# A change to a kernel

A Trainium2 kernel in Tile for eight cores. Each change is traced through the code before it is run; then its result is given, and at the end why.

## The inputs

From the reference program:

~~~python
kernel_name = 'mk_seq_postln_d1_jaxref_r8_59decb'
_drawn_inputs = setup_float32
def setup_float32(seed: int=0):
    np.random.seed(seed)
    _w = jnp.asarray
    def _L0_attn_setup():
        import jax, jax.numpy as jnp
        import numpy as np
        B, T, D = (2, 256, 512)
        H, KVH = (32, 8)
        HD = D // H
        key = jax.random.key(0)
        ks = jax.random.split(key, 5)
        s = 0.02
        return {'x': jax.random.normal(ks[0], (B, T, D), dtype=jnp.float32), 'Wq': jax.random.normal(ks[1], (D, D), dtype=jnp.float32) * s, 'bq': jnp.zeros((D,), dtype=jnp.float32), 'Wk': jax.random.normal(ks[2], (D, KVH * HD), dtype=jnp.float32) * s, 'bk': jnp.zeros((KVH * HD,), dtype=jnp.float32), 'Wv': jax.random.normal(ks[3], (D, KVH * HD), dtype=jnp.float32) * s, 'bv': jnp.zeros((KVH * HD,), dtype=jnp.float32), 'Wo': jax.random.normal(ks[4], (D, D), dtype=jnp.float32) * s, 'bo': jnp.zeros((D,), dtype=jnp.float32)}
    _L0_attn_in = _L0_attn_setup()
    def _L0_ffn_setup():
        import jax, jax.numpy as jnp
        import numpy as np
        HIDDEN = 512
        INTER = 1376
        def _ternary_quantize(w):
            scale = jnp.mean(jnp.abs(w))
            return jnp.clip(jnp.round(w / scale), -1.0, 1.0) * scale
        key = jax.random.key(0)
        kx, kg, ku, kd = jax.random.split(key, 4)
        x = jax.random.normal(kx, (2, 256, HIDDEN), dtype=jnp.float32)
        w_gate = _ternary_quantize(jax.random.normal(kg, (INTER, HIDDEN), dtype=jnp.float32) * 0.02)
        w_up = _ternary_quantize(jax.random.normal(ku, (INTER, HIDDEN), dtype=jnp.float32) * 0.02)
        w_down = _ternary_quantize(jax.random.normal(kd, (HIDDEN, INTER), dtype=jnp.float32) * 0.02)
        return {'x': x, 'w_gate': w_gate, 'w_up': w_up, 'w_down': w_down}
    _L0_ffn_in = _L0_ffn_setup()
    _d = {'L0_attn_x': _L0_attn_in['x'], 'L0_attn_Wq': _L0_attn_in['Wq'], 'L0_attn_bq': _L0_attn_in['bq'], 'L0_attn_Wk': _L0_attn_in['Wk'], 'L0_attn_bk': _L0_attn_in['bk'], 'L0_attn_Wv': _L0_attn_in['Wv'], 'L0_attn_bv': _L0_attn_in['bv'], 'L0_attn_Wo': _L0_attn_in['Wo'], 'L0_attn_bo': _L0_attn_in['bo'], 'L0_ffn_w_gate': _L0_ffn_in['w_gate'], 'L0_ffn_w_up': _L0_ffn_in['w_up'], 'L0_ffn_w_down': _L0_ffn_in['w_down']}
    _x0 = _d['L0_attn_x']
    _d['L0_attn_x'] = jax.random.normal(jax.random.fold_in(jax.random.key(0), 1), (4, 256, 512), dtype=_x0.dtype)
    del _x0
    return _d
def setup_float32(seed=0):
    import zlib
    import numpy as np
    out = dict(_drawn_inputs(seed))
    spreads = {'L0_attn_bq': (0.0, 0.8),
     'L0_attn_bk': (0.0, 0.8),
     'L0_attn_bv': (0.0, 0.1),
     'L0_attn_bo': (0.0, 0.1)}
    factors = {'L0_attn_Wq': 8.0, 'L0_attn_Wk': 8.0}
    for name, (base, spread) in spreads.items():
        noise = np.random.default_rng([zlib.crc32(name.encode()), seed]).standard_normal(out[name].shape)
        drawn = base * np.exp(spread * noise) if base else spread * noise
        out[name] = jnp.asarray(drawn.astype(out[name].dtype))
    for name, factor in factors.items():
        out[name] = (out[name] * factor).astype(out[name].dtype)
    return out
def setup_inputs():
    return {k: jnp.asarray(v).astype(jnp.bfloat16) for k, v in setup_float32(0).items()}
~~~

## The kernel

This version passes the check below. Lines that stand in the diff are not repeated here, as marked.

~~~python
from concourse import mybir
import concourse.bass as bass
A = mybir.ActivationFunctionType
ALU = mybir.AluOpType
AX = mybir.AxisListType
BF = mybir.dt.bfloat16
F32 = mybir.dt.float32
I16 = mybir.dt.int16
NEG = -1.0e30
EPS = 1e-5
C = 0.5 - 2.0 ** -16
ALL = ("core_a", "core_b", "hbm")
def input_shard_spec():
    return {
        "L0_attn_x": (("core_a", "core_b"), None, None),
        "L0_ffn_w_gate": (ALL, None),
# ... lines 17 to 29 stand in the diff
        def psb(name, dt=F32, shape=(128, 512)):
            return ps.tile(list(shape), dt, name=name, tag="b", bufs=3)
# ... lines 32 to 116 stand in the diff
        every = sb.tile([128, 8, 512], BF, name="every")
# ... lines 118 to 318 stand in the diff
                          in_=every[:].rearrange("p (b s) d -> p b s d", s=2))
~~~

## The check

Each version is built for the chip and then run in the instruction-level simulator with its race detector on. The run must end, and the outputs must be finite and agree with the reference within bounds. A version can fail by a data race, a semaphore race, a deadlock, NaN or inf, wrong values, a read of memory that it has not written, or a refusal by the build. The simulator fills memory that was never written with NaN and refuses most reads of bytes that still belong to an earlier tile. Tile gives a tile its slot at its first write; tiles of one tag take their slots in the order in which the code first writes them, while other ready work may be reordered; a deadlock over slots is found when the kernel is built.

## Change 1, to the kernel above

~~~diff
--- before.py
+++ after.py
@@ -17,13 +17,19 @@
         "L0_ffn_w_up": (ALL, None),
         "L0_ffn_w_down": (ALL, None),
     }
+class InOrder:
+    def __init__(self, tc, eng):
+        self.tc, self.eng = tc, eng
+    def __getattr__(self, name):
+        fn = getattr(self.eng, name)
+        def call(*args, **kw):
+            return self.tc.keep_in_program_order(fn(*args, **kw))
+        return call
 def kernel(tc, ins, outs):
     nc = tc.nc
     x = ins["L0_attn_x"]
     out = outs[0]
-    pid_sp = nc.sync.partition_id()
-    pid_pe = nc.tensor.partition_id()
-    pid_pl = nc.gpsimd.partition_id()
+    sp, pe, act, dve, pool = (InOrder(tc, e) for e in (nc.sync, nc.tensor, nc.scalar, nc.vector, nc.gpsimd))
     with tc.sbuf_pool(name="sb", bufs=1) as sb, tc.psum_pool(name="ps", bufs=1) as ps:
         def psa(name, dt=F32, shape=(128, 512)):
             return ps.tile(list(shape), dt, name=name, tag="a", bufs=3)
@@ -32,85 +38,86 @@
         def psc(name, dt=F32, shape=(128, 512)):
             return ps.tile(list(shape), dt, name=name, tag="c", bufs=2)
         xt = sb.tile([128, 2, 512], BF, name="xt")
-        nc.sync.dma_start(out=xt[:], in_=x[0].rearrange("(t p) d -> p t d", p=128))
+        sp.dma_start(out=xt[:], in_=x[0].rearrange("(t p) d -> p t d", p=128))
         wk = sb.tile([128, 4, 128], BF, name="wk")
-        nc.scalar.dma_start(out=wk[:], in_=ins["L0_attn_Wk"].rearrange("(k p) c -> p k c", p=128))
-        wq = sb.tile([128, 4, 512], BF, name="wq")
-        nc.sync.dma_start(out=wq[:], in_=ins["L0_attn_Wq"].rearrange("(k p) c -> p k c", p=128))
+        act.dma_start(out=wk[:], in_=ins["L0_attn_Wk"].rearrange("(p k) c -> p k c", k=4))
+        wq = sb.tile([128, 2, 2, 512], BF, name="wq")
+        wqv = ins["L0_attn_Wq"].rearrange("(p h k) c -> h p k c", h=2, k=2)
+        sp.dma_start(out=wq[:, 0], in_=wqv[0])
+        sp.dma_start(out=wq[:, 1], in_=wqv[1])
+        wv = sb.tile([128, 4, 128], BF, name="wv")
+        act.dma_start(out=wv[:], in_=ins["L0_attn_Wv"].rearrange("(p k) c -> p k c", k=4))
         brow = sb.tile([1, 1280], BF, name="brow")
-        nc.scalar.dma_start(out=brow[:, 0:512], in_=ins["L0_attn_bq"].rearrange("(o c) -> o c", o=1))
-        nc.scalar.dma_start(out=brow[:, 512:640], in_=ins["L0_attn_bk"].rearrange("(o c) -> o c", o=1))
-        nc.scalar.dma_start(out=brow[:, 640:768], in_=ins["L0_attn_bv"].rearrange("(o c) -> o c", o=1))
-        nc.scalar.dma_start(out=brow[:, 768:1280], in_=ins["L0_attn_bo"].rearrange("(o c) -> o c", o=1))
-        wv = sb.tile([128, 4, 128], BF, name="wv")
-        nc.sync.dma_start(out=wv[:], in_=ins["L0_attn_Wv"].rearrange("(k p) c -> p k c", p=128))
+        def bias(name, lo, n):
+            sp.dma_start(out=brow[:, lo:lo + n], in_=ins[name].rearrange("(o c) -> o c", o=1))
+        bias("L0_attn_bk", 512, 128)
+        bias("L0_attn_bq", 0, 512)
         wgn = sb.tile([128, 2, 512], BF, name="wgn")
         wun = sb.tile([128, 2, 512], BF, name="wun")
         for wn, key in ((wgn, "L0_ffn_w_gate"), (wun, "L0_ffn_w_up")):
-            nc.sync.dma_start(out=wn[:, 0, :], in_=ins[key][0:128, :])
-            nc.sync.dma_start(out=wn[0:44, 1, :], in_=ins[key][128:172, :])
+            sp.dma_start(out=wn[:, 0, :], in_=ins[key][0:128, :])
+            sp.dma_start(out=wn[0:44, 1, :], in_=ins[key][128:172, :])
+        bias("L0_attn_bv", 640, 128)
         wdn = sb.tile([64, 1376], BF, name="wdn")
-        nc.sync.dma_start(out=wdn[:], in_=ins["L0_ffn_w_down"][:, :])
+        sp.dma_start(out=wdn[:], in_=ins["L0_ffn_w_down"][:, :])
         wo = sb.tile([128, 4, 512], BF, name="wo")
         for j in range(4):
-            nc.sync.dma_start(
-                out=wo[:, j, :],
-                in_=ins["L0_attn_Wo"].rearrange("(g j d) c -> j g d c", g=8, j=4)[j],
-            )
+            sp.dma_start(out=wo[:, j, :], in_=ins["L0_attn_Wo"].rearrange("(g j d) c -> j g d c", g=8, j=4)[j])
+        bias("L0_attn_bo", 768, 512)
+        pid_sp = nc.sync.partition_id()
         xq = sb.tile([128, 512], BF, name="xq")
-        nc.sync.dma_start(out=xq[:], in_=x[0].rearrange("(i s) d -> i s d", s=2)[:, bass.ds(pid_sp % 2, 1), :])
+        sp.dma_start(out=xq[:], in_=x[0].rearrange("(i s) d -> i s d", s=2)[:, bass.ds(pid_sp % 2, 1), :])
+        pid_pe = nc.tensor.partition_id()
+        ppe = nc.tensor.snap(pid_pe % 2)
+        pid_pl = nc.gpsimd.partition_id()
+        zz = sb.tile([128, 128], BF, name="zz")
+        dve.memset(zz[:], 0.0)
+        ones = sb.tile([1, 256], BF, name="ones")
+        dve.memset(ones[:], 1.0)
+        warm = sb.tile([128, 1], F32, name="warm")
+        act.activation(out=warm[:], in_=zz[:, 0:1], func=A.Exp)
         ident = sb.tile([128, 128], BF, name="ident")
-        nc.gpsimd.memset(ident[:], 0.0)
-        nc.gpsimd.affine_select(out=ident[:], in_=ident[:], compare_op=ALU.not_equal, fill=1.0,
-                                base=0, pattern=[[-1, 128]], channel_multiplier=1)
-        i32r = sb.tile([32, 4, 32], BF, name="i32r")
-        nc.gpsimd.memset(i32r[:], 0.0)
-        nc.gpsimd.affine_select(out=i32r[:], in_=i32r[:], compare_op=ALU.not_equal, fill=1.0,
-                                base=0, pattern=[[0, 4], [-1, 32]], channel_multiplier=1)
-        strips = sb.tile([32, 2, 192], BF, name="strips")
-        nc.gpsimd.memset(strips[:], 0.0)
-        for p in range(2):
-            nc.gpsimd.affine_select(out=strips[:, p, :], in_=strips[:, p, :], compare_op=ALU.is_ge, fill=NEG,
-                                    base=64 + p, pattern=[[-1, 192]], channel_multiplier=2)
-        strip = sb.tile([32, 1, 192], BF, name="strip")
-        nc.gpsimd.tensor_copy(out=strip[:], in_=strips[:, bass.ds(pid_pl % 2, 1), :])
+        pool.affine_select(out=ident[:], in_=zz[:], compare_op=ALU.not_equal, fill=1.0,
+                           base=0, pattern=[[-1, 128]], channel_multiplier=1)
+        strips = sb.tile([64, 2, 128], BF, name="strips")
+        for s in range(2):
+            pool.affine_select(out=strips[:, s, :], in_=zz[0:64], compare_op=ALU.is_ge, fill=NEG,
+                               base=s, pattern=[[-1, 128]], channel_multiplier=2)
+        strip = sb.tile([64, 1, 128], BF, name="strip")
+        pool.tensor_copy(out=strip[:], in_=strips[:, bass.ds(pid_pl % 2, 1), :])
         sel = sb.tile([32, 2, 128], BF, name="sel")
-        nc.gpsimd.memset(sel[:], -1.0)
-        nc.gpsimd.affine_select(out=sel[:], in_=sel[:], compare_op=ALU.is_ge, fill=0.0,
-                                base=0, pattern=[[-4, 2], [0, 128]], channel_multiplier=1)
-        nc.gpsimd.affine_select(out=sel[:], in_=sel[:], compare_op=ALU.is_ge, fill=0.0,
-                                base=3, pattern=[[4, 2], [0, 128]], channel_multiplier=-1)
+        for s in range(2):
+            pool.affine_select(out=sel[:, s, :], in_=zz[0:32], compare_op=ALU.not_equal, fill=-1.0,
+                               base=-s, pattern=[[0, 128]], channel_multiplier=1)
+        ipat = sb.tile([64, 4, 4, 32], BF, name="ipat")
+        for b in range(2):
+            pool.affine_select(out=ipat[:, b], in_=zz[0:64].rearrange("p (j r) -> p j r", j=4),
+                               compare_op=ALU.not_equal, fill=1.0,
+                               base=-32 * b, pattern=[[0, 4], [-1, 32]], channel_multiplier=1)
         mske = sb.tile([128, 2], F32, name="mske")
-        nc.vector.memset(mske[:, 0:1], 0.0)
-        nc.vector.memset(mske[:, 1:2], 0.25)
+        dve.memset(mske[:, 0:1], 0.0)
+        dve.memset(mske[:, 1:2], 0.25)
         for T in range(4):
-            nc.vector.memset(mske[32 * T:32 * T + 16, 0:1], 0.25)
-            nc.vector.memset(mske[32 * T:32 * T + 16, 1:2], 0.0)
-        ones = sb.tile([1, 256], BF, name="ones")
-        nc.vector.memset(ones[:], 1.0)
-        negc = sb.tile([128, 1], F32, name="negc")
-        nc.vector.memset(negc[:], -C)
+            dve.memset(mske[32 * T:32 * T + 16, 0:1], 0.25)
+            dve.memset(mske[32 * T:32 * T + 16, 1:2], 0.0)
         mhalf = sb.tile([128, 1], F32, name="mhalf")
-        nc.vector.memset(mhalf[:], -0.5)
+        dve.memset(mhalf[:], -0.5)
         ST = sb.tile([128, 4, 2, 2, 128], BF, name="ST")
-        MV = sb.tile([128, 4, 6, 128], BF, name="MV")
-        MP = sb.tile([128, 4, 4, 8], BF, name="MP")
-        nc.vector.memset(MP[:], 0.0)
-        nc.gpsimd.memset(MV[32:64], 0.0)
-        nc.gpsimd.memset(MV[64:128], 0.0)
-        i32b = i32r[:].rearrange("p j r -> p (j r)").unsqueeze(1).broadcast_to([32, 4, 128])
-        for base, lo in ((32, 0), (64, 1)):
-            nc.vector.tensor_copy(out=MV[base:base + 32, :, lo, :], in_=i32b)
-            nc.vector.tensor_copy(out=MV[base:base + 32, :, lo + 4, :], in_=i32b)
-        a0 = strip[:, 0:1, 64:192].broadcast_to([32, 16, 128])
-        a1 = strip[:, 0:1, 0:128].broadcast_to([32, 16, 128])
-        nc.vector.tensor_copy(out=ST[32:64].rearrange("p a b c k -> p (a b c) k"), in_=a0)
-        nc.vector.tensor_copy(out=ST[64:96].rearrange("p a b c k -> p (a b c) k"), in_=a1)
+        MV = sb.tile([128, 4, 4, 128], BF, name="MV")
+        MP = sb.tile([128, 4, 4, 2], BF, name="MP")
+        dve.tensor_copy(out=MV[32:64].rearrange("p t b q -> p (t b) q"),
+                        in_=zz[0:32].unsqueeze(1).broadcast_to([32, 16, 128]))
+        dve.tensor_copy(out=ipat[:, 2:4], in_=ipat[:, 0:2])
+        for T in range(4):
+            dve.tensor_copy(out=MV[64:128, T].rearrange("p b q -> p (b q)"),
+                            in_=ipat[:].rearrange("p b j r -> p (b j r)"))
         for T in range(4):
             for t in range(2):
-                nc.vector.tensor_copy(out=ST[96:128, T, :, t, :], in_=sel[:])
+                dve.tensor_copy(out=ST[32:64, T, :, t, :], in_=sel[:])
+        dve.tensor_copy(out=ST[64:128].rearrange("p a b c k -> p (a b c) k"),
+                        in_=strip[:].broadcast_to([64, 16, 128]))
         vaug = sb.tile([128, 2, 8, 17], BF, name="vaug")
-        nc.vector.memset(vaug[:, :, :, 16:17], 1.0)
+        dve.memset(vaug[:, :, :, 16:17], 1.0)
         gT = sb.tile([128, 4, 8, 172], BF, name="gT")
         uT = sb.tile([128, 4, 8, 172], BF, name="uT")
         dT = sb.tile([128, 8, 11, 64], BF, name="dT")
@@ -118,201 +125,259 @@
         mg = sb.tile([128, 4, 172], BF, name="mg")
         mu = sb.tile([128, 4, 172], BF, name="mu")
         md = sb.tile([128, 11, 64], BF, name="md")
-        nc.vector.memset(md[96:128, 10, :], 0.0)
+        dve.memset(md[96:128, 10, :], 0.0)
+        def dummy(tile, n):
+            for _ in range(n):
+                pe.matmul(tile[:], lhsT=zz[:], rhs=zz[:].unsqueeze(1).broadcast_to([128, 4, 128]), start=True, stop=True)
         with tc.collective(replica_groups=[list(range(8))], sems=4,
                            shared_outs=[gT[:], uT[:], dT[:], every[:]]) as cc:
-            pxt = psc("pxt", BF, (128, 4, 2, 128))
+            wm = psb("wm")
+            dummy(wm, 6)
+            pxa = psc("pxa", BF, (128, 2, 2, 128))
+            pxb = psc("pxb", BF, (128, 2, 2, 128))
+            for k in range(4):
+                for t in range(2):
+                    pe.transpose((pxa if k < 2 else pxb)[:, k % 2, t, :],
+                                 xt[:, t, :].rearrange("p (c k) -> p k c", k=4)[:, k, :], ident[:])
+            xT = sb.tile([128, 4, 256], BF, name="xT")
+            dve.tensor_copy(out=xT[:, 0:2], in_=pxa[:].rearrange("p k t c -> p k (t c)"))
+            act.copy(out=xT[:, 2:4], in_=pxb[:].rearrange("p k t c -> p k (t c)"))
+            pk = psa("pk", F32, (128, 256))
+            for k in range(4):
+                pe.matmul(pk[:], lhsT=wk[:, k, :], rhs=xT[:, k, :], start=(k == 0), stop=False)
+            pe.matmul(pk[:], lhsT=brow[:, 512:640], rhs=ones[:, 0:256], start=False, stop=True)
+            wqr = sb.tile([128, 4, 4, 8, 16], BF, name="wqr")
+            def reorder(eng, k):
+                eng.tensor_copy(out=wqr[:, k], in_=wq[:, k // 2, k % 2, :].rearrange("p (g j d) -> p j g d", g=8, j=4))
+            reorder(dve, 0)
+            reorder(dve, 1)
+            keo = sb.tile([128, 2, 256], BF, name="keo")
+            dve.tensor_scalar(out=keo[:, 0], in0=pk[:], scalar1=mske[:, 0:1], scalar2=None, op0=ALU.mult)
+            act.activation(out=keo[:, 1], in_=pk[:], func=A.Copy, scale=mske[:, 1:2])
+            bqr = sb.tile([1, 4, 8, 16], BF, name="bqr")
+            reorder(pool, 3)
+            reorder(dve, 2)
+            dve.tensor_copy(out=bqr[:], in_=brow[:, 0:512].rearrange("p (g j d) -> p j g d", g=8, j=4))
+            def st_k(eng, T):
+                eng.tensor_copy(out=ST[0:32, T].rearrange("p a t k -> p a (t k)"), in_=keo[32 * T:32 * T + 32])
+            st_k(dve, 0)
+            st_k(pool, 2)
+            st_k(pool, 3)
+            pqs = [psa("pq", F32, (128, 2, 128)) for _ in range(2)]
+            for pq in pqs:
+                pe.matmul(pq[:], lhsT=zz[0:1], rhs=zz[0:1].unsqueeze(1).broadcast_to([1, 2, 128]), start=True, stop=False)
+            for k in range(4):
+                for j in range(4):
+                    pe.matmul(pqs[j // 2][:, j % 2, :], lhsT=wqr[:, k, j].rearrange("p g d -> p (g d)"),
+                              rhs=xT[:, k, bass.ds(ppe, 128, step=2)], start=False, stop=False)
+            for j in range(4):
+                pe.matmul(pqs[j // 2][:, j % 2, :], lhsT=bqr[:, j].rearrange("p g d -> p (g d)"), rhs=ones[:, 0:128],
+                          start=False, stop=(j % 2 == 1))
+            qsb = sb.tile([128, 4, 4, 32], BF, name="qsb")
+            qo = qsb[:].rearrange("p b j r -> p j b r")
+            dve.tensor_copy(out=qo[:, 0:2], in_=pqs[0][:].rearrange("p j (b r) -> p j b r", b=4))
+            act.copy(out=qo[:, 2:4], in_=pqs[1][:].rearrange("p j (b r) -> p j b r", b=4))
+            def mv_q(eng, T):
+                eng.tensor_copy(out=MV[0:32, T], in_=qsb[32 * T:32 * T + 32].rearrange("p b j r -> p b (j r)"))
+            mv_q(dve, 0)
+            st_k(dve, 1)
+            mv_q(dve, 1)
+            mv_q(pool, 2)
+            mv_q(pool, 3)
+            pv = psb("pv", F32, (128, 2, 128))
             for t in range(2):
                 for k in range(4):
-                    nc.tensor.transpose(pxt[:, k, t, :], xt[:, t, 128 * k:128 * k + 128], ident[:])
-            xT = sb.tile([128, 4, 256], BF, name="xT")
-            nc.vector.tensor_copy(out=xT[:, 0:2], in_=pxt[:, 0:2].rearrange("p k t c -> p k (t c)"))
-            nc.scalar.copy(out=xT[:, 2:4], in_=pxt[:, 2:4].rearrange("p k t c -> p k (t c)"))
-            pk = psa("pk", F32, (128, 256))
-            nc.tensor.matmul(pk[:], lhsT=brow[:, 512:640], rhs=ones[:, 0:256], start=True, stop=False)
-            for k in range(4):
-                nc.tensor.matmul(pk[:], lhsT=wk[:, k, :], rhs=xT[:, k, :], start=False, stop=(k == 3))
-            keo = sb.tile([128, 2, 256], BF, name="keo")
-            nc.vector.tensor_scalar(out=keo[:, 0], in0=pk[:], scalar1=mske[:, 0:1], scalar2=None, op0=ALU.mult)
-            nc.scalar.activation(out=keo[:, 1], in_=pk[:], func=A.Copy, scale=mske[:, 1:2])
-            for T in range(4):
-                nc.vector.tensor_copy(out=ST[0:32, T].rearrange("p a t k -> p a (t k)"), in_=keo[32 * T:32 * T + 32])
-            wqr = sb.tile([128, 4, 4, 8, 16], BF, name="wqr")
-            for k in range(4):
-                eng = nc.vector if k % 2 == 0 else nc.gpsimd
-                eng.tensor_copy(out=wqr[:, k], in_=wq[:, k, :].rearrange("p (g j d) -> p j g d", g=8, j=4))
-            bqr = sb.tile([1, 4, 8, 16], BF, name="bqr")
-            nc.vector.tensor_copy(out=bqr[:], in_=brow[:, 0:512].rearrange("p (g j d) -> p j g d", g=8, j=4))
-            pq = psa("pq", F32, (128, 4, 128))
-            ppe = nc.tensor.snap(pid_pe % 2)
-            for j in range(4):
-                nc.tensor.matmul(pq[:, j, :], lhsT=bqr[:, j].rearrange("p g d -> p (g d)"), rhs=ones[:, 0:128],
-                                 start=True, stop=False)
+                    pe.matmul(pv[:, t, :], lhsT=xT[:, k, 128 * t:128 * t + 128], rhs=wv[:, k, :],
+                              start=(k == 0), stop=False)
+                pe.matmul(pv[:, t, :], lhsT=ones[:, 0:128], rhs=brow[:, 640:768], start=False, stop=True)
+            act.copy(out=vaug[:, :, :, 0:16], in_=pv[:].rearrange("p t (g d) -> p t g d", g=8))
+            incs = []
+            def ffn_shard(wn, mine, dst, sem, tile):
                 for k in range(4):
-                    nc.tensor.matmul(pq[:, j, :], lhsT=wqr[:, k, j].rearrange("p g d -> p (g d)"),
-                                     rhs=xT[:, k, bass.ds(ppe, 128, step=2)], start=False, stop=(k == 3))
-            qsb = sb.tile([128, 4, 4, 32], BF, name="qsb")
-            qo = qsb[:].rearrange("p b j r -> p j b r")
-            qi = pq[:].rearrange("p j (b r) -> p j b r", b=4)
-            nc.vector.tensor_copy(out=qo[:, 0:2], in_=qi[:, 0:2])
-            nc.scalar.copy(out=qo[:, 2:4], in_=qi[:, 2:4])
-            for T in range(4):
-                src = qsb[32 * T:32 * T + 32].rearrange("p b j r -> p b (j r)")
-                nc.vector.tensor_copy(out=MV[0:32, T, 0:4, :], in_=src)
-                nc.vector.tensor_copy(out=MV[0:32, T, 4:6, :], in_=src[:, 2:4])
-            pv = psa("pv", F32, (128, 2, 128))
-            for t in range(2):
-                nc.tensor.matmul(pv[:, t, :], lhsT=ones[:, 0:128], rhs=brow[:, 640:768], start=True, stop=False)
-                for k in range(4):
-                    nc.tensor.matmul(pv[:, t, :], lhsT=xT[:, k, 128 * t:128 * t + 128], rhs=wv[:, k, :],
-                                     start=False, stop=(k == 3))
-            nc.scalar.copy(out=vaug[:, :, :, 0:16], in_=pv[:].rearrange("p t (g d) -> p t g d", g=8))
-            incs = []
-            for wn, mine, dst, sem in ((wgn, mg, gT, 0), (wun, mu, uT, 1)):
-                pw = psc("pw", BF, (128, 4, 172))
-                for k in range(4):
-                    nc.tensor.transpose(pw[:, k, 0:128], wn[:, 0, 128 * k:128 * k + 128], ident[:])
-                    nc.tensor.transpose(pw[:, k, 128:172], wn[0:44, 1, 128 * k:128 * k + 128], ident[0:44, 0:44])
-                (nc.vector.tensor_copy if sem == 0 else nc.scalar.copy)(out=mine[:], in_=pw[:])
+                    pe.transpose(tile[:, k, 0:128], wn[:, 0, 128 * k:128 * k + 128], ident[:])
+                    pe.transpose(tile[:, k, 128:172], wn[0:44, 1, 128 * k:128 * k + 128], ident[0:44, 0:44])
+                act.copy(out=mine[:], in_=tile[:])
                 incs.append(cc.remote_dma_broadcast_einops(dst[:], mine[:], remote_sem=cc.sems[sem],
                                                            repeat="R p k f -> S p k R f"))
-            pwd = psc("pwd", BF, (128, 11, 64))
-            for a in range(11):
-                n = 128 if a < 10 else 96
-                nc.tensor.transpose(pwd[0:n, a, :], wdn[:, 128 * a:128 * a + n], ident[0:64, 0:64])
-            nc.vector.tensor_copy(out=md[:, 0:10, :], in_=pwd[:, 0:10, :])
-            nc.vector.tensor_copy(out=md[0:96, 10, :], in_=pwd[0:96, 10, :])
-            incs.append(cc.remote_dma_broadcast_einops(dT[:].rearrange("p r a h -> p r (a h)"),
-                                                       md[:].rearrange("p a h -> p (a h)"),
-                                                       remote_sem=cc.sems[2], repeat="R p f -> S p R f"))
+            def down_shard():
+                pwd = psb("pwd", BF, (128, 11, 64))
+                for a in range(11):
+                    n = 128 if a < 10 else 96
+                    pe.transpose(pwd[0:n, a, :], wdn[:, 128 * a:128 * a + n], ident[0:64, 0:64])
+                act.activation(out=md[:, 0:10, :], in_=pwd[:, 0:10, :], func=A.Copy, scale=128.0)
+                act.activation(out=md[0:96, 10, :], in_=pwd[0:96, 10, :], func=A.Copy, scale=128.0)
+                incs.append(cc.remote_dma_broadcast_einops(dT[:].rearrange("p r a h -> p r (a h)"),
+                                                           md[:].rearrange("p a h -> p (a h)"),
+                                                           remote_sem=cc.sems[2], repeat="R p f -> S p R f"))
             on = sb.tile([128, 4, 8, 16], BF, name="on")
-            for T in range(4):
+            live = {}
+            def scores(T):
                 s01 = psa("s01")
                 for b, lo, w in ((0, 0, 64), (1, 128, 128)):
-                    nc.tensor.matmul(s01[:, lo:lo + 2 * w], lhsT=MV[:, T, b, :], rhs=ST[:, T, :, 0, 0:w],
-                                     start=True, stop=True)
+                    pe.matmul(s01[:, lo:lo + 2 * w], lhsT=MV[:, T, b, :], rhs=ST[:, T, :, 0, 0:w],
+                              start=True, stop=True)
                 s2 = psa("s2")
                 s2v = s2[:, 0:384].rearrange("p (a k) -> p a k", a=2)
-                nc.tensor.matmul(s2v[:, :, 0:128], lhsT=MV[:, T, 2, :], rhs=ST[:, T, :, 0, :], start=True, stop=True)
-                nc.tensor.matmul(s2v[:, :, 128:192], lhsT=MV[:, T, 4, :], rhs=ST[:, T, :, 1, 0:64], start=True, stop=True)
+                pe.matmul(s2v[:, :, 0:128], lhsT=MV[0:64, T, 2, :], rhs=ST[0:64, T, :, 0, :], start=True, stop=True)
+                pe.matmul(s2v[:, :, 128:192], lhsT=MV[:, T, 2, :], rhs=ST[:, T, :, 1, 0:64], start=True, stop=True)
                 s3 = psa("s3")
                 s3v = s3[:].rearrange("p (a k) -> p a k", a=2)
-                nc.tensor.matmul(s3v[:, :, 0:128], lhsT=MV[:, T, 3, :], rhs=ST[:, T, :, 0, :], start=True, stop=True)
-                nc.tensor.matmul(s3v[:, :, 128:256], lhsT=MV[:, T, 5, :], rhs=ST[:, T, :, 1, :], start=True, stop=True)
+                pe.matmul(s3v[:, :, 0:128], lhsT=MV[0:64, T, 3, :], rhs=ST[0:64, T, :, 0, :], start=True, stop=True)
+                pe.matmul(s3v[:, :, 128:256], lhsT=MV[:, T, 3, :], rhs=ST[:, T, :, 1, :], start=True, stop=True)
                 srcs = [s01[:, 0:128].rearrange("p (a k) -> p a k", a=2),
                         s01[:, 128:384].rearrange("p (a k) -> p a k", a=2), s2v, s3v]
+                for b in range(4):
+                    dve.tensor_reduce(out=MP[:, T, b, :], in_=srcs[b], axis=AX.X, op=ALU.max)
+            def maxrows(T):
                 pm = psc("pm", BF, (128, 4, 128))
                 for b in range(4):
-                    nc.vector.tensor_reduce(out=MP[:, T, b, :].rearrange("p (a c) -> p a c", a=2)[:, :, b],
-                                            in_=srcs[b], axis=AX.X, op=ALU.max)
-                    nc.tensor.transpose(pm[96:104, b, :], MP[:, T, b, :], ident[:])
-                nc.vector.tensor_copy(out=MV[96:104, T, 0:4, :], in_=pm[96:104, 0:4, :])
-                nc.scalar.copy(out=MV[96:104, T, 4:6, :], in_=pm[96:104, 2:4, :])
+                    pe.transpose(pm[32:34, b, :], MP[:, T, b, :], ident[:])
+                act.copy(out=MV[32:34, T], in_=pm[32:34])
+            def probs(T):
                 pts = []
                 for par in range(2):
-                    st = psb("st")
-                    nc.tensor.matmul(st[:], lhsT=ST[:, T, par, 0, :], rhs=MV[:, T, 0:4, :], start=True, stop=True)
+                    st = psb("st", F32, (128, 4, 128))
+                    pe.matmul(st[:, 0:2], lhsT=ST[:, T, par, 0, :], rhs=MV[:, T, 0:2, :], start=True, stop=True)
+                    pe.matmul(st[:, 2:4], lhsT=ST[0:64, T, par, 0, :], rhs=MV[0:64, T, 2:4, :], start=True, stop=True)
                     pt = sb.tile([128, 4, 128], BF, name="pt", bufs=4)
-                    nc.scalar.activation(out=pt[:].rearrange("p b q -> p (b q)"), in_=st[:], func=A.Exp)
+                    act.activation(out=pt[:], in_=st[:], func=A.Exp)
                     pts.append(pt)
                 st1 = psb("st1", F32, (128, 2, 2, 128))
                 for par in range(2):
-                    nc.tensor.matmul(st1[:, par], lhsT=ST[:, T, par, 1, :], rhs=MV[:, T, 4:6, :], start=True, stop=True)
+                    pe.matmul(st1[:, par], lhsT=ST[:, T, par, 1, :], rhs=MV[:, T, 2:4, :], start=True, stop=True)
                 pt1 = sb.tile([128, 2, 2, 128], BF, name="pt1", bufs=2)
-                nc.scalar.activation(out=pt1[:], in_=st1[:], func=A.Exp)
+                act.activation(out=pt1[:], in_=st1[:], func=A.Exp)
+                live[T] = pts, pt1
+            def values(T):
+                pts, pt1 = live[T]
                 o = psc("o", F32, (128, 4, 2, 17))
                 for par in range(2):
                     g = 2 * T + par
                     for b in range(4):
-                        nc.tensor.matmul(o[:, b, par, :], lhsT=pts[par][:, b, :], rhs=vaug[:, 0, g, :],
-                                         start=True, stop=(b < 2))
+                        pe.matmul(o[:, b, par, :], lhsT=pts[par][:, b, :], rhs=vaug[:, 0, g, :],
+                                  start=True, stop=(b < 2))
                         if b >= 2:
-                            nc.tensor.matmul(o[:, b, par, :], lhsT=pt1[:, par, b - 2, :], rhs=vaug[:, 1, g, :],
-                                             start=False, stop=True)
+                            pe.matmul(o[:, b, par, :], lhsT=pt1[:, par, b - 2, :], rhs=vaug[:, 1, g, :],
+                                      start=False, stop=True)
                 rec = sb.tile([128, 4, 2, 1], F32, name="rec", bufs=2)
-                nc.vector.reciprocal(out=rec[:], in_=o[:, :, :, 16:17])
-                nc.vector.tensor_tensor(out=on[:, :, 2 * T:2 * T + 2, :], in0=o[:, :, :, 0:16],
-                                        in1=rec[:].broadcast_to([128, 4, 2, 16]), op=ALU.mult)
-            pot = psc("pot", BF, (128, 4, 4, 32))
-            for b in range(4):
-                nc.tensor.transpose(pot[:, b].rearrange("p j r -> p (j r)"),
-                                    on[:, b].rearrange("p g d -> p (g d)"), ident[:])
+                dve.reciprocal(out=rec[:], in_=o[:, :, :, 16:17])
+                dve.tensor_tensor(out=on[:, :, 2 * T:2 * T + 2, :], in0=o[:, :, :, 0:16],
+                                  in1=rec[:].broadcast_to([128, 4, 2, 16]), op=ALU.mult)
+            scores(0)
+            ffn_shard(wgn, mg, gT, 0, psb("pwg", BF, (128, 4, 172)))
+            ffn_shard(wun, mu, uT, 1, psb("pwu", BF, (128, 4, 172)))
+            maxrows(0)
+            scores(1)
+            down_shard()
+            probs(0)
+            for T in range(1, 4):
+                maxrows(T)
+                if T < 3:
+                    scores(T + 1)
+                probs(T)
+                values(T - 1)
+            pys = [psa("py", F32, (128, 256)) for _ in range(2)]
+            for h in range(2):
+                cs = slice(256 * h, 256 * h + 256)
+                pe.matmul(pys[h][:], lhsT=ones[:, 0:128], rhs=brow[:, 768 + 256 * h:1024 + 256 * h], start=True, stop=False)
+                pe.matmul(pys[h][:], lhsT=ident[:], rhs=xq[:, cs], start=False, stop=False)
+            values(3)
+            act.activation(out=warm[:], in_=zz[:, 0:1], func=A.Silu)
             oT = sb.tile([128, 4, 4, 32], BF, name="oT")
-            ov = pot[:].rearrange("p b j r -> p j b r")
-            nc.vector.tensor_copy(out=oT[:, 0:2], in_=ov[:, 0:2])
-            nc.scalar.copy(out=oT[:, 2:4], in_=ov[:, 2:4])
-            py = psa("py")
-            nc.tensor.matmul(py[:], lhsT=ones[:, 0:128], rhs=brow[:, 768:1280], start=True, stop=False)
-            nc.tensor.matmul(py[:], lhsT=ident[:], rhs=xq[:], start=False, stop=False)
-            for j in range(4):
-                nc.tensor.matmul(py[:], lhsT=oT[:, j].rearrange("p b r -> p (b r)"), rhs=wo[:, j, :],
-                                 start=False, stop=(j == 3))
-            def layernorm(src, dst, nm):
-                stt = sb.tile([128, 6], F32, name=nm + "s")
-                nc.vector.bn_stats(out=stt[:], in_=src)
+            for hb in range(2):
+                pot = psc("pot", BF, (128, 2, 4, 32))
+                for b in (2 * hb, 2 * hb + 1):
+                    pe.transpose(pot[:, b % 2].rearrange("p j r -> p (j r)"),
+                                 on[:, b].rearrange("p g d -> p (g d)"), ident[:])
+                (dve.tensor_copy if hb == 0 else act.copy)(out=oT[:, :, 2 * hb:2 * hb + 2, :],
+                                                           in_=pot[:].rearrange("p b j r -> p j b r"))
+            for h in range(2):
+                for j in range(4):
+                    pe.matmul(pys[h][:], lhsT=oT[:, j].rearrange("p b r -> p (b r)"),
+                              rhs=wo[:, j, 256 * h:256 * h + 256], start=False, stop=(j == 3))
+            wm2 = psa("wm2")
+            dummy(wm2, 6)
+            def layernorm(srcs, dst, nm):
+                stt = sb.tile([128, 2, 6], F32, name=nm + "s")
+                for h in range(2):
+                    dve.bn_stats(out=stt[:, h, :], in_=srcs[h])
                 mv = sb.tile([128, 2], F32, name=nm + "m")
-                nc.vector.bn_aggr(out=mv[:], in_=stt[:])
+                dve.bn_aggr(out=mv[:], in_=stt[:])
                 ve = sb.tile([128, 1], F32, name=nm + "v")
-                nc.vector.tensor_scalar(out=ve[:], in0=mv[:, 1:2], scalar1=EPS, scalar2=None, op0=ALU.add)
+                dve.tensor_scalar(out=ve[:], in0=mv[:, 1:2], scalar1=EPS, scalar2=None, op0=ALU.add)
                 rs = sb.tile([128, 1], F32, name=nm + "r")
-                nc.gpsimd.tensor_tensor(out=rs[:], in0=ve[:], in1=mhalf[:], op=ALU.pow)
-                nc.vector.tensor_scalar(out=dst, in0=src, scalar1=mv[:, 0:1], scalar2=rs[:],
-                                        op0=ALU.subtract, op1=ALU.mult)
+                pool.tensor_tensor(out=rs[:], in0=ve[:], in1=mhalf[:], op=ALU.pow)
+                cen = [sb.tile([128, 256], F32, name=f"{nm}c{h}") for h in range(2)]
+                for h in (1, 0):
+                    dve.tensor_scalar(out=cen[h][:], in0=srcs[h], scalar1=mv[:, 0:1], scalar2=None, op0=ALU.subtract)
+                act.activation(out=dst[:, 256:512], in_=cen[1][:], func=A.Copy, scale=rs[:])
+                dve.tensor_scalar(out=dst[:, 0:256], in0=cen[0][:], scalar1=rs[:], scalar2=None, op0=ALU.mult)
             x1 = sb.tile([128, 512], BF, name="x1")
-            layernorm(py[:], x1[:], "l1")
-            px1 = psc("px1", BF, (128, 4, 128))
-            for k in range(4):
-                nc.tensor.transpose(px1[:, k, :], x1[:, 128 * k:128 * k + 128], ident[:])
+            layernorm([pys[0][:], pys[1][:]], x1, "l1")
             x1T = sb.tile([128, 4, 128], BF, name="x1T")
-            nc.vector.tensor_copy(out=x1T[:], in_=px1[:])
+            for h in range(2):
+                px1 = psc("px1", BF, (128, 2, 128))
+                for k in range(2):
+                    pe.transpose(px1[:, k, :], x1[:, 256 * h + 128 * k:256 * h + 128 * k + 128], ident[:])
+                (dve.tensor_copy if h == 0 else act.copy)(out=x1T[:, 2 * h:2 * h + 2], in_=px1[:])
             for s, dst in ((0, gT), (1, uT), (2, dT)):
                 cc.wait_inc(cc.sems[s], incs[s], acquire=[dst[:]])
             gv = gT[:].rearrange("p k r f -> p k (r f)")
             uv = uT[:].rearrange("p k r f -> p k (r f)")
             iq = sb.tile([128, 11, 128], BF, name="iq")
-            pd = psa("pd")
-            for g0 in range(0, 11, 4):
-                tiles = list(range(g0, min(g0 + 4, 11)))
-                n = len(tiles)
-                pg = psb("pg", F32, (128, 4, 128))
-                pu = psb("pu", F32, (128, 4, 128))
+            pds = []
+            groups = [(0, 4), (4, 4), (8, 2), (10, 1)]
+            def gate_up(gi):
+                g0, n = groups[gi]
+                get = psb if gi % 2 == 0 else psa
+                pg = get("pg", F32, (128, n, 128))
+                pu = get("pu", F32, (128, n, 128))
+                m = 128 if g0 < 10 else 96
                 for pw, wv_ in ((pg, gv), (pu, uv)):
-                    for q, a in enumerate(tiles):
+                    for q in range(n):
+                        a = g0 + q
+                        for k in range(4):
+                            pe.matmul(pw[0:m, q, :], lhsT=wv_[:, k, 128 * a:128 * a + m], rhs=x1T[:, k, :],
+                                      start=(k == 0), stop=(k == 3))
+                sg = sb.tile([128, n, 128], F32, name="sg", tag="sg", bufs=2)
+                act.activation(out=sg[0:m], in_=pg[0:m], func=A.Silu, scale=1.0 / 128.0)
+                v = sb.tile([128, n, 128], F32, name="v", tag="v", bufs=2)
+                dve.tensor_tensor(out=v[0:m], in0=sg[0:m], in1=pu[0:m], op=ALU.mult)
+                s = sb.tile([128, n, 128], F32, name="s", tag="s", bufs=2)
+                act.activation(out=s[0:m], in_=v[0:m], func=A.Sign)
+                w = sb.tile([128, n, 128], I16, name="w", tag="w", bufs=2)
+                dve.scalar_tensor_tensor(out=w[0:m], in0=s[0:m], scalar=-C, in1=v[0:m], op0=ALU.mult, op1=ALU.add)
+                dve.tensor_scalar(out=iq[0:m, g0:g0 + n], in0=w[0:m], scalar1=127.0, scalar2=-128.0,
+                                  op0=ALU.min, op1=ALU.max)
+            def down(gi, halves):
+                g0, n = groups[gi]
+                for h in halves:
+                    for a in range(g0, g0 + n):
                         m = 128 if a < 10 else 96
-                        for k in range(4):
-                            nc.tensor.matmul(pw[0:m, q, :], lhsT=wv_[:, k, 128 * a:128 * a + m], rhs=x1T[:, k, :],
-                                             start=(k == 0), stop=(k == 3))
-                pieces = [(128, 0, n)] if tiles[-1] < 10 else [(128, 0, n - 1), (96, n - 1, n)]
-                for m, lo, hi in pieces:
-                    sg = sb.tile([128, 4, 128], F32, name="sg", bufs=2)
-                    nc.scalar.activation(out=sg[0:m, lo:hi], in_=pg[0:m, lo:hi], func=A.Silu, scale=1.0 / 128.0)
-                    v = sb.tile([128, 4, 128], F32, name="v", bufs=2)
-                    nc.vector.tensor_tensor(out=v[0:m, lo:hi], in0=sg[0:m, lo:hi], in1=pu[0:m, lo:hi], op=ALU.mult)
-                    vp = sb.tile([128, 4, 128], I16, name="vp", bufs=2)
-                    vn = sb.tile([128, 4, 128], I16, name="vn", bufs=2)
-                    nc.scalar.activation(out=vp[0:m, lo:hi], in_=v[0:m, lo:hi], func=A.Relu, bias=negc[0:m])
-                    nc.scalar.activation(out=vn[0:m, lo:hi], in_=v[0:m, lo:hi], func=A.Relu, scale=-1.0, bias=negc[0:m])
-                    bp = sb.tile([128, 4, 128], BF, name="bp", bufs=2)
-                    bn = sb.tile([128, 4, 128], BF, name="bn", bufs=2)
-                    nc.vector.tensor_scalar(out=bp[0:m, lo:hi], in0=vp[0:m, lo:hi], scalar1=127.0, scalar2=128.0,
-                                            op0=ALU.min, op1=ALU.mult)
-                    nc.vector.tensor_scalar(out=bn[0:m, lo:hi], in0=vn[0:m, lo:hi], scalar1=128.0, scalar2=128.0,
-                                            op0=ALU.min, op1=ALU.mult)
-                    nc.vector.tensor_tensor(out=iq[0:m, g0 + lo:g0 + hi], in0=bp[0:m, lo:hi], in1=bn[0:m, lo:hi],
-                                            op=ALU.subtract)
-                for a in tiles:
-                    m = 128 if a < 10 else 96
-                    nc.tensor.matmul(pd[:], lhsT=iq[0:m, a, :], rhs=dT[0:m, :, a, :], start=(a == 0), stop=(a == 10))
-            dp = sb.tile([128, 512], I16, name="dp")
-            nc.scalar.activation(out=dp[:], in_=pd[:], func=A.Relu, bias=negc[:])
-            dn = sb.tile([128, 512], I16, name="dn")
-            nc.vector.tensor_scalar(out=dn[:], in0=pd[:], scalar1=C, scalar2=0.0, op0=ALU.add, op1=ALU.min)
-            y1 = sb.tile([128, 512], F32, name="y1")
-            nc.vector.scalar_tensor_tensor(out=y1[:], in0=dn[:], scalar=-128.0, in1=x1[:], op0=ALU.max, op1=ALU.add)
-            y2 = sb.tile([128, 512], F32, name="y2")
-            nc.vector.scalar_tensor_tensor(out=y2[:], in0=dp[:], scalar=127.0, in1=y1[:], op0=ALU.min, op1=ALU.add)
+                        pe.matmul(pds[h][:], lhsT=iq[0:m, a, :], rhs=dT[0:m, 4 * h:4 * h + 4, a, :],
+                                  start=(a == 0), stop=(a == 10))
+            gate_up(0)
+            gate_up(1)
+            pds.extend(psc("pd", F32, (128, 256)) for _ in range(2))
+            down(0, (0, 1))
+            gate_up(2)
+            gate_up(3)
+            down(1, (0, 1))
+            down(2, (0, 1))
+            down(3, (0, 1))
+            y2s = []
+            for h in range(2):
+                ds_ = sb.tile([128, 256], F32, name=f"ds{h}")
+                act.activation(out=ds_[:], in_=pds[h][:], func=A.Sign)
+                dw = sb.tile([128, 256], I16, name=f"dw{h}")
+                dve.scalar_tensor_tensor(out=dw[:], in0=ds_[:], scalar=-C, in1=pds[h][:], op0=ALU.mult, op1=ALU.add)
+                dc = sb.tile([128, 256], BF, name=f"dc{h}")
+                dve.tensor_scalar(out=dc[:], in0=dw[:], scalar1=127.0, scalar2=-128.0, op0=ALU.min, op1=ALU.max)
+                y2 = sb.tile([128, 256], F32, name=f"y2{h}")
+                dve.tensor_tensor(out=y2[:], in0=dc[:], in1=x1[:, 256 * h:256 * h + 256], op=ALU.add)
+                y2s.append(y2[:])
             mine = sb.tile([128, 512], BF, name="mine")
-            layernorm(y2[:], mine[:], "l2")
+            layernorm(y2s, mine, "l2")
             inc = cc.remote_dma_broadcast_einops(every[:], mine[:], remote_sem=cc.sems[3], repeat="R p f -> S p R f")
             cc.wait_inc(cc.sems[3], inc, acquire=[every[:]])
         nc.sync.dma_start(out=out.rearrange("b (i s) d -> i b s d", s=2),
~~~

### Trace

1. Hunks in order.
   - Hunk 1 adds `InOrder`, which passes each call through `tc.keep_in_program_order`, and drops the early partition ids.
   - Hunk 2 changes the contraction split of x, Wq, Wk and Wv. It reorders DMAs, adds `zz` and `ipat`, and makes `strip` [64,1,128] and `sel` [32,2,128]. The row layout of `ST`, `MV` and `MP` changes; `MV` goes from 6 blocks to 4 and `MP` from 8 columns to 2.
   - Hunk 3 splits `pxt`, `pq`, `py`, `pot`, `px1` and `pd` into two tiles each. It software-pipelines the heads, moves some copies to pool, rewrites the truncation with Sign, and computes layernorm by halves. PSUM tags stay a=3, b=3, c=2.

2. Does the new contraction split pair the right rows? `wk` uses `"(p k) c -> p k c", k=4`, so slot (p,k) holds row 4p+k. `xt[...].rearrange("p (c k) -> p k c", k=4)[:, k, :]` takes column 4c+k, and the transpose puts it on partition c of `xT[:, k]`. For `wq`, `"(p h k) c"` with h=k=2 gives row 4p+2h+k, and `reorder` reads `wq[:, k // 2, k % 2]`, which is again 4p+k. `wv` matches `wk`. The split is consistent.

3. Is every row of `ST` and `MV` written before a full-height read?
   - `ST` 0:32 comes from `st_k` for T=0,1 (dve) and T=2,3 (pool), rows 32:64 from `sel`, and rows 64:128 from `strip` broadcast to 16 blocks (4·2·2).
   - `MV` 0:32 comes from `mv_q` for T=0..3, rows 32:64 from `zz` (16 blocks), and rows 64:128 from `ipat` for each T.
   - `ipat[:, 0:2]` is written by pool and `[:, 2:4]` by the dve copy before its use. No row is left unwritten.

4. Is the mask right? `strips[:, s]` keeps 0 where s+2i−k ≥ 0, else NEG, for i in 0..63. `ipat[p, b, j, r]` is 1 at p = 32b+r for b=0,1, so row sums give strip[32b+r, k], the query 2i+s against key k.
   Blocks 2 and 3 reuse p = 32(b−2)+r, the query minus 128 against key minus 128, which is correct for t=1. For t=0 they must be unmasked, and the code uses `MV[0:64, T, 2, :]` with `ST[0:64, ...]`, leaving out the mask rows. In `probs`, `st[:, 0:2]` uses all rows and `st[:, 2:4]` uses 0:64. Zero times −1e30 is finite. The mask holds.

5. Do the maximum rows reach the right parity? `MP[:, T, b, :]` has two values, one for each parity. The transpose lands at `pm[32:34, b, :]`, and act copies to `MV[32:34, T]`. `sel[p, s]` is −1 only where p = s, so parity 0 subtracts row 32 and parity 1 row 33; rows 34:64 are zero on both sides.
   `scores(T)` reads these rows as zeros before `maxrows(T)` overwrites them. That write-after-read is tracked by Tile, and `maxrows(T)` also depends on the reduces of `scores(T)`. Exp arguments stay near or below zero, as they should.

6. Do the written-bits survive in `pqs`? The opener `pe.matmul(pq[:], lhsT=zz[0:1], ..., start=True, stop=False)` writes zeros over all 256 columns. Everything after it has `start=False`, with j=0,1 in bank 0 and j=2,3 in bank 1, k interleaved. By the Trainium skill's PSUM page the start flag clears bits over a whole bank, so one opener for each bank is the sound form; each later matmul adds.
   The column block j%2=0 never gets `stop=True`. The same page says the last flag has no observable effect on hardware, so on the chip the missing stop costs nothing.

7. Other groups sharing a bank: `pv` closes t=0 before t=1 starts. `o` finishes each (b, par) pair before the next. `gate_up` finishes k=0..3 for each q. `pys` and `pds` have a bank for each half, so opening `pys` before `values(3)` and interleaving `down` calls clear nothing of another group.

8. Can the fixed order deadlock over slots? A cycle needs a slot whose release comes later in program order than the first write wanting it.
   - Tag a: pk, pq, pq, then s01/s2/s3 for T=0. pk is read by `keo` and the pqs by `qo` earlier. Scores of T=1..3 follow the reduces of the previous head. Then py, py, wm2. `gate_up(1)` takes two slots after layernorm l1 has read the pys; `gate_up(3)` takes two slots whose earlier holders are finished.
   - Tag b: wm, pv, pwg, pwu, pwd, then st, st, st1 for each head, each read by an Exp right after. `gate_up(0)` and `gate_up(2)` use four tiles, the first two read before the last two.
   - Tag c: pxa, pxb, pm0, pm1, o0, pm2, o1, pm3, o2, o3, pot, pot, px1, px1, pd, pd. Each has its reader before the write two places on. The pds are created early, but the first write is in `down(0)`, after the px1 copies.

9. SBUF rotation: `pt` bufs=4 holds heads T−1 and T. In the first loop trip probs(1) fills slots 3 and 4, then values(0) frees two. At T=2, probs(2) takes those, then values(1) frees. At T=3, probs(3) takes the slots of head 1, freed in the previous trip. `pt1` with 2 follows the same count. `sg`, `v`, `s`, `w` with bufs=2 have all readers inside their own `gate_up`. No slot is held by a later instruction.

10. Could pool operands be illegal? `st_k(pool, 2)` reads `keo[64:96]` and writes `ST[0:32, 2]`; `mv_q(pool, 2)` is similar. All are SBUF, so the no-PSUM rule holds. The skill describes each core as working on its own 16 partitions and does not say whether an ordinary copy may shift partitions on this engine. This stays a residual risk. `reorder(pool, 3)` is unshifted and SBUF only.

11. Truncation: `w = v − C·sign(v)` goes to int16. For v=0.3 it is about −0.2, giving 0. For v=3.7 it is about 3.2, giving 3. For v=−3.7, −3. That equals the former pair of rectified branches. Clamping to [−128,127] is unchanged. The factor 128 moved from `iq` to `md` (`scale=128.0`), exact in bf16, so `pd` has the same scale. `md[96:128, 10]` is zeroed and its data rows written before the broadcast.

12. Layernorm: two `bn_stats` of 256 columns fill `stt[:, 0..1, :]`, and `bn_aggr` merges equal counts. `cen` and `rs` feed act for columns 256:512 and dve for 0:256, so both halves of `dst` are written. `scalar_tensor_tensor` reads one PSUM operand (`pds[h]`), as the PSUM page allows.

13. Same-bank engine pairs: `xT`, `qo` and `oT` now split dve and act across different banks; `keo` has both reading pk, which Tile serializes. The mixed 64-row and 128-row matmuls into one bank both start at row 0, so they share row groups and are not disjoint row tiles. The collective semaphores 0..3 keep one broadcast and one wait each.

14. Weighing: no step found a failure. The riskiest new accesses are the rows of `MV`/`ST` read at full height, closed by the copies that step 3 lists, and the interleaved `pqs` groups, closed by the zero opener. What remains is the partition-shifted pool copy and the unseen behaviour of `keep_in_program_order`. The forecast is that it passes.

Verdict before the run: it passes the check (chance of passing: 83 in 100).

### Result

The version passed the check.

## Why change 1 passed

A near version deadlocked:

~~~text
concourse.bass_interp.DeadlockException: Deadlock detected!
Tile y2_769 (needed by I-770, InstTensorTensor from kernel.py::26) is waiting for a slot of tag 'y2' (without tag= or offset=, a tile's tag is its name) of pool 'sb' (bufs=1); all of that tag's slots are held by y2_761.
If the tiles on a line above must be live at the same time, raise bufs= for their tag or give some of them another tag.
Core 0, ins I-773, InstBNStats from kernel.py::26 deadlocked waiting for instruction I-770, InstTensorTensor from kernel.py::26 to start in instruction I-773
[cut]
~~~

From that version to this one (the hunks that bear on the fault; 4 others are left out):

~~~diff
--- before.py
+++ after.py
@@ -367,11 +368,11 @@
             y2s = []
             for h in range(2):
-                ds_ = sb.tile([128, 256], F32, name="ds")
+                ds_ = sb.tile([128, 256], F32, name=f"ds{h}")
                 act.activation(out=ds_[:], in_=pds[h][:], func=A.Sign)
-                dw = sb.tile([128, 256], I16, name="dw")
+                dw = sb.tile([128, 256], I16, name=f"dw{h}")
                 dve.scalar_tensor_tensor(out=dw[:], in0=ds_[:], scalar=-C, in1=pds[h][:], op0=ALU.mult, op1=ALU.add)
-                dc = sb.tile([128, 256], BF, name="dc")
+                dc = sb.tile([128, 256], BF, name=f"dc{h}")
                 dve.tensor_scalar(out=dc[:], in0=dw[:], scalar1=127.0, scalar2=-128.0, op0=ALU.min, op1=ALU.max)
-                y2 = sb.tile([128, 256], F32, name="y2")
+                y2 = sb.tile([128, 256], F32, name=f"y2{h}")
                 dve.tensor_tensor(out=y2[:], in0=dc[:], in1=x1[:, 256 * h:256 * h + 256], op=ALU.add)
                 y2s.append(y2[:])
~~~

The easiest break is the tail. `layernorm(y2s, mine, "l2")` needs both halves of y2 live at once: the loop `for h in range(2)` writes both before layernorm reads either.

This version names them `name=f"y2{h}"`. By the tag rule, which the message repeats, an untagged tile's tag is its name. So there are two tags with one slot each in pool `sb`, which has `bufs=1`.

The near version wrote `name="y2"`, giving both halves one slot. Its message says that y2_769 waits for a slot of tag 'y2' held by y2_761, and that the InstBNStats I-773 waits for I-770, the addition that writes y2_769.

The code makes this a cycle on any order. The first half is still read by the subtraction with `scalar1=mv[:, 0:1]`. `mv` comes from `bn_aggr` over all of `stt`, whose second half needs the statistics of y2_769. That tile needs the slot which only the subtraction's completion would free. Program order on the engine is not needed for it.

The PSUM rotations of tags a, b and c and the `pt` rotation close, as steps 8 and 9 count. The build found the near version's cycle, so no program reached a chip.

The trace in hindsight. The forecast was right. No step that bears on the result proved false, but some details are wrong. Step 8 says that the pds are created early, while `pds.extend(...)` stands on the line right before `down(0, (0, 1))`; the rotation it counts is unaffected. Step 1 places the new split of x in hunk 2, while it is made by the transposes of hunk 3, and it lists the shape of `sel` as changed, which it is not. The slot steps, 8 and 9, carried the result, but they stop short of the deciding place. Step 9 counts `pt`, `pt1`, `sg`, `v`, `s` and `w`, and nowhere does the trace count the single-slot tiles `y2{h}` that must be live together. Step 12 reads layernorm for values only, and step 14 names "the rows of `MV`/`ST` read at full height" and the interleaved `pqs` groups as the riskiest accesses. So the true risk was passed without being examined. Step 10's doubt about a pool copy that shifts partitions is settled for the simulator only. Step 14's doubt about the unseen `keep_in_program_order` did not matter to this cycle.

To carry over. When a change splits a tile into halves made in a loop or comprehension, check whether a later step needs both halves before it releases either. If so, give them different names or enough `bufs` in a `bufs=1` pool.
